# A change to a kernel

A Trainium2 kernel in Tile for eight cores. Each change is traced through the code before it is run; then its result is given, and at the end why.

## The inputs

From the reference program:

~~~python
kernel_name = 'mk_seq_postln_d2_jaxref_r4_bee1ac'
~~~

The reference program's inputs, by name, type and shape, before any split over the cores:

~~~text
L0_attn_x: bfloat16 [4, 1024, 512]
L0_attn_wq: bfloat16 [512, 512]
L0_attn_wk: bfloat16 [512, 512]
L0_attn_wv: bfloat16 [512, 512]
L0_attn_wo: bfloat16 [512, 512]
L0_attn_bo: bfloat16 [512]
L0_ffn_W1: bfloat16 [2048, 512]
L0_ffn_b1: bfloat16 [2048]
L0_ffn_W2: bfloat16 [512, 2048]
L0_ffn_b2: bfloat16 [512]
L1_attn_Wq: bfloat16 [512, 512]
L1_attn_bq: bfloat16 [512]
L1_attn_Wk: bfloat16 [512, 512]
L1_attn_bk: bfloat16 [512]
L1_attn_Wv: bfloat16 [512, 512]
L1_attn_bv: bfloat16 [512]
L1_attn_Wo: bfloat16 [512, 512]
L1_attn_bo: bfloat16 [512]
L1_ffn_W0: bfloat16 [2048, 512]
L1_ffn_bias0: bfloat16 [2048]
L1_ffn_W1: bfloat16 [512, 2048]
L1_ffn_bias1: bfloat16 [512]
~~~

## The kernel

This version passes the check below.

~~~python
import math
import numpy as np
from concourse import mybir, bass, bass_isa
from concourse.libnrt import get_dma_mask_from_physical, PhysicalAddress, logical_to_physical_core_id
F32 = mybir.dt.float32
BF = mybir.dt.bfloat16
FP16 = mybir.dt.float16
ALU = mybir.AluOpType
AF = mybir.ActivationFunctionType
AX = mybir.AxisListType
GROUPS = [list(range(8))]
ALL8 = ("core_a", "core_b", "hbm")
def input_shard_spec():
    return {
        "L0_attn_x": (("core_a", "core_b"), None, None),
        "L0_attn_wq": (None, "hbm"),
        "L0_attn_wk": (None, "hbm"),
        "L0_attn_wv": (None, "hbm"),
        "L0_ffn_W1": (ALL8, None),
        "L0_ffn_W2": (None, ALL8),
        "L1_attn_Wq": (ALL8, None),
        "L1_attn_Wk": (ALL8, None),
        "L1_attn_Wv": (ALL8, None),
        "L1_attn_Wo": (ALL8, None),
        "L1_ffn_W0": (ALL8, None),
        "L1_ffn_W1": (None, ALL8),
    }
class Peers:
    def __init__(self, tc):
        self.tc = tc
    def arms(self):
        return self.tc.SwitchCoreId([mybir.EngineType.Pool], n=128)
    @staticmethod
    def target(arm, rank):
        d = logical_to_physical_core_id(
            arm.logical - arm.logical % 8 + rank, arm.node_id_4, trn_type="TRN2")
        mask = get_dma_mask_from_physical(int(arm) % 128, d)
        return PhysicalAddress.from_phys(d), mask
    @staticmethod
    def incoming(arm, ranks):
        n = 0
        base = arm.logical - arm.logical % 8
        for r in ranks:
            s = logical_to_physical_core_id(base + r, arm.node_id_4, trn_type="TRN2")
            d = logical_to_physical_core_id(arm.logical, arm.node_id_4, trn_type="TRN2")
            n += bin(get_dma_mask_from_physical(s, d)).count("1")
        return n
def kernel(tc, ins, outs):
    nc = tc.nc
    out = outs[0]
    pid = nc.partition_id()
    half = pid % 2
    PE, ACT, DVE, POOL, SP = nc.tensor, nc.scalar, nc.vector, nc.gpsimd, nc.sync
    SCALE = 1.0 / math.sqrt(32.0)
    MAGIC = 12582912.0
    peers = Peers(tc)
    decay = np.exp(-np.arange(1024, dtype=np.float64) / 1024.0)
    dk = decay.reshape(2, 2, 2, 128).transpose(1, 3, 0, 2).reshape(2, 128, 4)
    dec_dram = nc.inline_tensor(
        np.ascontiguousarray(np.concatenate([dk, 1e-6 / dk], axis=2).astype(np.float32)), name="decay_tab")
    eye = np.eye(128, dtype=np.float32)
    bf = mybir.dt.np(BF)
    eyeb_dram = nc.inline_tensor(eye.astype(bf), name="eyeb_tab")
    cm = np.where(np.arange(128)[:, None] <= np.arange(128)[None, :], 3.0e38, 0.0)
    cm_dram = nc.inline_tensor(cm.astype(bf), name="cmask_tab")
    bm = np.zeros((128, 132), dtype=np.float32)
    for j in range(4):
        bm[j * 32:(j + 1) * 32, j * 32:(j + 1) * 32] = 1.0
        bm[j * 32:(j + 1) * 32, 128 + j] = 1.0
    f32_dram = nc.inline_tensor(np.ascontiguousarray(np.concatenate([eye, bm, bm], axis=1)), name="f32_tab")
    with tc.sbuf_pool(name="const", bufs=1) as cst, \
         tc.sbuf_pool(name="wts", bufs=1) as wp, \
         tc.manual_schedule(engines={mybir.EngineType.PE, mybir.EngineType.Activation, mybir.EngineType.DVE}):
        at_cm = tc.sbuf_pool(name="attn", bufs=1)
        at = at_cm.__enter__()
        pool = {}
        ps_cm = tc.psum_pool(name="ps1", bufs=1)
        pool["p"] = ps_cm.__enter__()
        bufs = {"s": 3, "a": 1, "m": 1}
        def psS(shape, dt, name):
            return pool["p"].tile(shape, dt, tag="s", bufs=bufs["s"], name=name)
        def psA(shape, dt, name):
            return pool["p"].tile(shape, dt, tag="a", bufs=bufs["a"], name=name)
        def psM(shape, dt, name):
            return pool["p"].tile(shape, dt, tag="m", bufs=bufs["m"], name=name)
        xin = at.tile([128, 8, 512], BF, name="xin")
        xd = ins["L0_attn_x"]
        def load_x(eng, t0, n):
            eng.dma_start(out=xin[:, t0:t0 + n, :],
                          in_=xd[0, t0 * 128:(t0 + n) * 128, :].rearrange("(t p) d -> p t d", p=128))
        wq = at.tile([128, 4, 256], BF, name="wq")
        wk = at.tile([128, 4, 256], BF, name="wk")
        wv = at.tile([128, 4, 256], BF, name="wv")
        w1n = at.tile([128, 2, 512], BF, name="w1n")
        w2n = at.tile([128, 4, 256], BF, name="w2n")
        qkn = wp.tile([128, 512], BF, name="qkn")
        von = wp.tile([128, 512], BF, name="von")
        f0n = wp.tile([128, 2, 512], BF, name="f0n")
        f1n = wp.tile([128, 4, 256], BF, name="f1n")
        identb = cst.tile([128, 128], BF, name="identb")
        cmask = cst.tile([128, 128], BF, name="cmask")
        f32t = cst.tile([128, 392], F32, name="f32t")
        identf = f32t[:, 0:128]
        bmask = f32t[:, 128:392].rearrange("p (a b) -> p a b", a=2)
        def load_c(eng, tl, nm):
            eng.dma_start(out=tl[:], in_=ins[nm][:, :].rearrange("(c p) d -> p c d", p=128))
        load_x(SP, 0, 2)
        ACT.dma_start(out=identb[:], in_=eyeb_dram[:, :])
        load_c(ACT, wk, "L0_attn_wk")
        load_c(SP, wq, "L0_attn_wq")
        load_c(ACT, w1n, "L0_ffn_W1")
        load_x(SP, 2, 2)
        load_c(ACT, w2n, "L0_ffn_W2")
        load_c(SP, wv, "L0_attn_wv")
        SP.dma_start(out=cmask[:], in_=cm_dram[:, :])
        SP.dma_start(out=f32t[:], in_=f32_dram[:, :])
        load_x(SP, 4, 2)
        load_x(SP, 6, 2)
        SP.dma_start(out=qkn[0:64, :], in_=ins["L1_attn_Wq"][:, :])
        SP.dma_start(out=qkn[64:128, :], in_=ins["L1_attn_Wk"][:, :])
        SP.dma_start(out=von[0:64, :], in_=ins["L1_attn_Wv"][:, :])
        SP.dma_start(out=von[64:128, :], in_=ins["L1_attn_Wo"][:, :])
        load_c(SP, f0n, "L1_ffn_W0")
        load_c(SP, f1n, "L1_ffn_W1")
        bst = cst.tile([36, 128], BF, name="bstage")
        SP.dma_start(out=bst[0:16, :], in_=ins["L0_ffn_b1"][:].rearrange("(c p) -> c p", p=128))
        SP.dma_start(out=bst[16:32, :], in_=ins["L1_ffn_bias0"][:].rearrange("(c p) -> c p", p=128))
        SP.dma_start(out=bst[32:36, :], in_=ins["L1_attn_bq"][:].rearrange("(c p) -> c p", p=128))
        wo = wp.tile([128, 4, 512], BF, name="wo")
        wod = ins["L0_attn_wo"]
        SP.dma_start(out=wo[:, 0:2, :], in_=wod[bass.ds(half * 256, 256), :].rearrange("(c p) d -> p c d", p=128))
        SP.dma_start(out=wo[:, 2:4, :], in_=wod[bass.ds(256 - half * 256, 256), :].rearrange("(c p) d -> p c d", p=128))
        xown = wp.tile([128, 4, 512], BF, name="xown")
        for q in range(2):
            SP.dma_start(out=xown[:, 2 * q:2 * q + 2, :],
                         in_=xd[0, bass.ds(half * 256 + q * 512, 256), :].rearrange("(t p) d -> p t d", p=128))
        brow = cst.tile([1, 5, 512], BF, name="brow")
        for i, nm in enumerate(("L0_attn_bo", "L1_attn_bk", "L1_attn_bv", "L1_attn_bo", "L1_ffn_bias1")):
            SP.dma_start(out=brow[:, i, :], in_=ins[nm][None, :])
        b2bc = cst.tile([128, 512], BF, name="b2bc")
        SP.dma_start(out=b2bc[:], in_=ins["L0_ffn_b2"][:].partition_broadcast(128))
        dtab = cst.tile([128, 8], F32, name="dtab")
        SP.dma_start(out=dtab[:], in_=dec_dram[bass.ds(half, 1), :, :].rearrange("o p c -> (o p) c"))
        ACT.preload_act_table_set("natural_log_exp_and_others")
        ones = cst.tile([128, 512], BF, name="ones")
        DVE.memset(ones[:], 1.0)
        zeros = cst.tile([1, 32], BF, name="zeros")
        DVE.memset(zeros[:], 0.0)
        onesf = cst.tile([128, 128], F32, name="onesf")
        DVE.memset(onesf[:], 1.0)
        epsc = cst.tile([128, 3], F32, name="epsc")
        DVE.memset(epsc[:, 0:1], 1e-5)
        DVE.memset(epsc[:, 1:2], MAGIC)
        DVE.memset(epsc[:, 2:3], -0.5)
        def warm(n):
            pw = psS([128, 512], F32, "warm")
            for _ in range(n):
                PE.matmul(pw[:], lhsT=ones[:, 0:128], rhs=ones[:], start=True, stop=True)
        warm(7)
        xT = at.tile([128, 4, 1024], BF, name="xT")
        KQ = at.tile([128, 2, 2, 1024], BF, name="KQ")
        V = at.tile([128, 8, 256], BF, name="V")
        def make_xT(ch, eng):
            pt = psM([128, 4, 2, 128], BF, "xtp")
            for t in range(2):
                for c in range(4):
                    PE.transpose(pt[:, c, t, :], xin[:, 2 * ch + t, c * 128:(c + 1) * 128], identb[:])
            eng(xT[:, :, ch * 256:(ch + 1) * 256], pt[:].rearrange("p c t w -> p c (t w)"))
        part = {}
        def proj_KQ(g, ch, k, eng=None, psX=psM):
            if k == 0:
                part["kq"] = psX([128, 2, 256], F32, "projT")
            ps = part["kq"]
            for c in range(4):
                PE.matmul(ps[:, k, :], lhsT=(wk, wq)[k][:, c, g * 128:(g + 1) * 128],
                          rhs=xT[:, c, ch * 256:(ch + 1) * 256], start=(c == 0), stop=(c == 3))
            if k:
                (eng or DVE.tensor_copy)(KQ[:, g, :, ch * 256:(ch + 1) * 256], ps[:])
        def proj_V(ch, t, eng=None):
            if t == 0:
                part["v"] = psM([128, 2, 256], F32, "projV")
            ps = part["v"]
            for c in range(4):
                PE.matmul(ps[:, t, :], lhsT=xT[:, c, (2 * ch + t) * 128:(2 * ch + t + 1) * 128],
                          rhs=wv[:, c, :], start=(c == 0), stop=(c == 3))
            if t:
                (eng or DVE.tensor_copy)(V[:, 2 * ch:2 * ch + 2, :], ps[:])
        def gather(dst, src, stream):
            with tc.collective(replica_groups=GROUPS, stream=stream, shared_outs=[dst[:]], sems=1) as cc:
                inc = cc.remote_dma_broadcast_einops(dst[:], src[:], remote_sem=cc.sems[0], repeat="R p f -> S p R f")
                cc.wait_inc(cc.sems[0], inc, acquire=[dst[:]])
        am = cst.tile([128, 2], F32, name="am")
        amg = cst.tile([128, 8, 2], F32, name="amg")
        dl = cst.tile([128, 2], F32, name="dl")
        dl2 = cst.tile([128, 2], F32, name="dl2")
        dlb = cst.tile([128, 4], F32, name="dlb")
        sh1 = wp.tile([128, 2048], BF, name="sh1")
        sh2 = wp.tile([128, 1024], BF, name="sh2")
        WF = wp.tile([128, 8, 2048], BF, name="WF")
        WA = wp.tile([128, 8, 1024], BF, name="WA")
        T = [at.tile([128, 1024], BF, name="T%d" % i) for i in range(2)]
        wflat = [w1n[:].rearrange("p a b -> p (a b)"), w2n[:].rearrange("p a b -> p (a b)")]
        cp = cst.tile([128, 4], F32, name="cp")
        cnts = cst.tile([1, 4], F32, name="cnts")
        cng = cst.tile([1, 8, 4], F32, name="cng")
        al = cst.tile([1, 4], F32, name="al")
        aln = cst.tile([1, 2, 2], F32, name="aln")
        alb = cst.tile([128, 4], F32, name="alb")
        bcolf = cst.tile([128, 36], F32, name="bcolf")
        def absmax(i):
            DVE.tensor_reduce(am[:, i:i + 1], wflat[i], axis=AX.X, op=ALU.max, apply_absolute_value=True)
        scr = cst.tile([128, 4], F32, name="scr")
        POOL.memset(scr[:], 1.0)
        def pool_pow(after):
            POOL.tensor_scalar(scr[0:1, 0:1], after, 0.0, 1.0, op0=ALU.mult, op1=ALU.add)
            POOL.tensor_tensor(scr[0:1, 1:2], scr[0:1, 0:1], epsc[0:1, 2:3], op=ALU.pow)
        def pool_reduce(after):
            POOL.tensor_scalar(scr[:, 2:3], after, 0.0, None, op0=ALU.mult)
            POOL.partition_all_reduce(scr[:, 3:4], scr[:, 2:3], 128, bass_isa.ReduceOp.max)
        def absmax_send():
            gather(amg, am, "amax")
        def thresholds():
            DVE.tensor_reduce(dl[:], amg[:].rearrange("p r k -> p k r"), axis=AX.X, op=ALU.max)
            POOL.partition_all_reduce(dl2[:], dl[:], 128, bass_isa.ReduceOp.max)
            pool_pow(dl2[0:1, 0:1])
            DVE.tensor_scalar(dlb[:, 0:2], dl2[:], 0.05, None, op0=ALU.mult)
            DVE.tensor_scalar(dlb[:, 2:4], dl2[:], -0.05, None, op0=ALU.mult)
        def ternarize(i):
            A = at.tile([128, 1024], BF, name="mA", tag="mA")
            B = at.tile([128, 1024], BF, name="mB", tag="mB")
            DVE.tensor_scalar(A[:], wflat[i], dlb[:, i:i + 1], None, op0=ALU.is_gt)
            DVE.tensor_scalar(B[:], wflat[i], dlb[:, 2 + i:3 + i], None, op0=ALU.is_lt)
            DVE.tensor_tensor(T[i][:], A[:], B[:], op=ALU.subtract)
        def trans_block(dst_aps, src_aps, eng=None):
            pt = psM([128, len(src_aps), 128], BF, "wtp")
            for j, s in enumerate(src_aps):
                PE.transpose(pt[:, j, :], s, identb[:])
            (eng or DVE.tensor_copy)(dst_aps, pt[:])
        def wf1():
            trans_block(sh1[:, 0:1024].rearrange("p (c k) -> p c k", c=8),
                        [T[0][:, h * 512 + c * 128:h * 512 + (c + 1) * 128] for c in range(4) for h in range(2)])
        def wf2():
            trans_block(sh1[:, 1024:2048].rearrange("p (h k) -> p h k", h=8),
                        [T[1][:, o * 256 + h * 128:o * 256 + (h + 1) * 128] for h in range(2) for o in range(4)])
            gather(WF, sh1, "wf")
        s2 = sh2[:].rearrange("p (c m) -> p c m", c=4)
        def wa1():
            trans_block(s2[:, :, 0:128], [qkn[:, c * 128:(c + 1) * 128] for c in range(4)])
        def wa2():
            trans_block(s2[:, :, 128:256], [von[:, c * 128:(c + 1) * 128] for c in range(4)])
            gather(WA, sh2, "wa")
        def wg():
            trans_block(sh3[:, 0:1024].rearrange("p (c k) -> p c k", c=8),
                        [f0n[:, h, c * 128:(c + 1) * 128] for c in range(4) for h in range(2)], ACT.copy)
            trans_block(sh3[:, 1024:2048].rearrange("p (c k) -> p c k", c=8),
                        [f1n[:, o, h * 128:(h + 1) * 128] for h in range(2) for o in range(4)], ACT.copy)
            gather(WG, sh3, "wg")
        def count(i):
            pq = psM([128, 2, 128], F32, "pq")
            for k, src in ((0, wflat[i]), (1, T[i][:])):
                for j in range(8):
                    PE.matmul(pq[:, k, :], lhsT=T[i][:, j * 128:(j + 1) * 128], rhs=src[:, j * 128:(j + 1) * 128],
                              start=(j == 0), stop=(j == 7))
            P = at.tile([128, 2, 128], F32, name="mP")
            DVE.tensor_tensor(P[:], pq[:], identf[:, None, :].to_broadcast([128, 2, 128]), op=ALU.mult)
            DVE.tensor_reduce(cp[:, 2 * i:2 * i + 2], P[:], axis=AX.X, op=ALU.add)
        def count_send():
            pc = psM([1, 4], F32, "pcnt")
            PE.matmul(pc[:], lhsT=onesf[:, 0:1], rhs=cp[:], start=True, stop=True)
            DVE.tensor_copy(cnts[:], pc[:])
            gather(cng, cnts, "cnt")
        def alphas():
            DVE.tensor_reduce(al[:], cng[:].rearrange("p r k -> p k r"), axis=AX.X, op=ALU.add)
            alv = al[:].rearrange("p (i k) -> p i k", k=2)
            DVE.tensor_scalar(aln[:, :, 1:2], alv[:, :, 1:2], 1.0, None, op0=ALU.max)
            DVE.reciprocal(aln[:, :, 1:2], aln[:, :, 1:2])
            DVE.tensor_tensor(aln[:, :, 0:1], alv[:, :, 0:1], aln[:, :, 1:2], op=ALU.mult)
        def alphas_b():
            pal = psM([128, 4], F32, "pal")
            PE.matmul(pal[:], lhsT=onesf[0:1, :], rhs=aln[:].rearrange("p i k -> p (i k)"), start=True, stop=True)
            DVE.tensor_copy(alb[:], pal[:])
        def bias_cols():
            pbc = psM([128, 36], BF, "pbc")
            PE.transpose(pbc[:], bst[:], identb[0:36, 0:36])
            DVE.tensor_copy(bcolf[:], pbc[:])
        x1 = wp.tile([128, 4, 512], FP16, name="x1")
        x1T = wp.tile([128, 4, 512], FP16, name="x1T")
        lnp = wp
        lnst = {}
        def ln_bn(src, k):
            st6 = lnp.tile([128, 6], F32, name="bst6", bufs=4)
            DVE.bn_stats(st6[:], src)
            mv = lnp.tile([128, 2], F32, name="bmv", bufs=4)
            DVE.bn_aggr(mv[:], st6[:])
            lnst[k] = [mv, lnp.tile([128, 1], F32, name="brs", bufs=4)]
        def ln_rs(k, how):
            mv, rs = lnst[k]
            if how == "lnexp":
                ACT.activation(rs[:], mv[:, 1:2], AF.Ln, bias=epsc[:, 0:1])
                ACT.activation(rs[:], rs[:], AF.Exp, scale=-0.5)
            elif how == "rsqrt":
                ACT.activation(rs[:], mv[:, 1:2], AF.Abs_reciprocal_sqrt, bias=epsc[:, 0:1])
            else:
                POOL.tensor_scalar(rs[:], mv[:, 1:2], 1e-5, None, op0=ALU.add)
                POOL.tensor_tensor(rs[:], rs[:], epsc[:, 2:3], op=ALU.pow)
        def ln_ap(dst, src, k):
            mv, rs = lnst[k]
            DVE.tensor_scalar(dst, src, mv[:, 0:1], rs[:], op0=ALU.subtract, op1=ALU.mult)
        def ln_all(dst, src, k, how):
            ln_bn(src, k)
            ln_rs(k, how)
            ln_ap(dst, src, k)
        def transp(dst, src, ident, dt, t, eng):
            pt = psM([128, 4, 128], dt, "trp")
            for c in range(4):
                PE.transpose(pt[:, c, :], src[:, c * 128:(c + 1) * 128], ident[:])
            eng(dst[:, :, t * 128:(t + 1) * 128], pt[:])
        identh = cst.tile([128, 128], FP16, name="identh")
        ctx = at.tile([128, 4, 2, 256], BF, name="ctx")
        cx = wp.tile([128, 2, 4, 256], BF, name="cx")
        def exchange_ctx(qh):
            with tc.collective(replica_groups=GROUPS, stream="ctx%d" % qh, shared_outs=[cx[:, qh, 2:4, :]], sems=1) as cc:
                for arm in peers.arms():
                    me = arm.logical % 8
                    pa, mask = peers.target(arm, me ^ 1)
                    cc.remote_dma(cx[:, qh, 2:4, :], ctx[:, 2 * qh + 1 - me % 2, :, :], remote_sem=cc.sems[0],
                                  pid=pa.pnc, routing_id=pa.rid, dma_engine_mask=mask)
                    cc.wait_inc(cc.sems[0], peers.incoming(arm, [me ^ 1]), acquire=[cx[:, qh, 2:4, :]])
            DVE.tensor_copy(cx[:, qh, 0:2, :].rearrange("p g w -> p (g w)"),
                            ctx[:, bass.ds(half + 2 * qh, 1), :, :].rearrange("p o g w -> p (o g w)"))
        wops = {}
        def wo_mm(t, parts=(0, 1)):
            q, w = t // 2, t % 2
            if 0 in parts:
                ps = wops[t] = psM([128, 512], F32, "wops")
                PE.matmul(ps[:], lhsT=ones[0:1, 0:128], rhs=brow[:, 0, :], start=True, stop=False)
                PE.matmul(ps[:], lhsT=identb[:], rhs=xown[:, t, :], start=False, stop=False)
            ps = wops[t]
            for c in [2 * z + y for z in parts for y in range(2)]:
                PE.matmul(ps[:], lhsT=cx[:, q, c, w * 128:(w + 1) * 128], rhs=wo[:, c, :], start=False, stop=(c == 3))
        steps = [(g, qc, kp) for qc in range(4) for g in range(2) for kp in range(qc + 1)]
        Pt = {}
        def scores(i):
            g, qc, kp = steps[i]
            diag = kp == qc
            wid = 384 if diag else 512
            sts = [psS([128, 2, 512], F32, "st") for hp in range(2)]
            for k in range(2):
                off = 128 if diag and k else 0
                for h in range(4):
                    r = h * 32
                    PE.matmul(sts[h // 2][:, h % 2, k * 256:k * 256 + 256 - off],
                              lhsT=KQ[r:r + 32, g, 0, (2 * kp + k) * 128:(2 * kp + k + 1) * 128],
                              rhs=KQ[r:r + 32, g, 1, qc * 256 + off:(qc + 1) * 256],
                              start=True, stop=True, tile_position=(r, 0))
            for hp in range(2):
                P = Pt[i, hp] = at.tile([128, 2, 512], BF, name="P", bufs=6)
                ACT.activation(P[:, :, 0:wid], sts[hp][:, :, 0:wid], AF.Exp, scale=SCALE)
        def causal(i):
            g, qc, kp = steps[i]
            if kp == qc:
                for hp in range(2):
                    Pv = Pt[i, hp][:].rearrange("p h (k w) -> p h k w", k=2)[:, :, :, 0:128]
                    DVE.tensor_tensor(Pv, Pv, cmask[:, None, None, :].to_broadcast([128, 2, 2, 128]), op=ALU.min)
        rng = at.tile([128, 8], F32, name="rng")
        rng1 = at.tile([128, 2], F32, name="rng1")
        unsafe = at.tile([1, 2], mybir.dt.int32, name="unsafe")
        def check_range(qh):
            DVE.tensor_reduce(rng1[:, qh:qh + 1], rng[:, 4 * qh:4 * qh + 4], axis=AX.X, op=ALU.max)
            pr = psM([1, 128], F32, "prng")
            PE.transpose(pr[:], rng1[:, qh:qh + 1], identf)
            rm = at.tile([1, 1], F32, name="rmax", bufs=2)
            DVE.tensor_reduce(rm[:], pr[:], axis=AX.X, op=ALU.max)
            DVE.tensor_scalar(unsafe[:, qh:qh + 1], rm[:], 40.0, None, op0=ALU.is_gt)
        def shifted_softmax(qh):
            flag = nc.values_load(unsafe[0:1, qh:qh + 1], min_val=0, max_val=1)
            with tc.If(flag != 0):
                pl = psM([128, 128], BF, "plow")
                PE.transpose(pl[:], cmask[:], identb[:])
                lim = at.tile([128, 896], BF, name="lim", tag="lim")
                DVE.memset(lim[:, 0:384], 1.5e38)
                DVE.memset(lim[:, 512:896], -1.5e38)
                DVE.tensor_scalar(lim[:, 384:512], pl[:], -1.5e38, None, op0=ALU.add)
                Qz = at.tile([128, 4, 128], BF, name="fbQ")
                DVE.memset(Qz[:], 0.0)
                with tc.For_i(0, 8, 1) as i:
                    shifted_block(qh, i // 2, i % 2, lim, Qz)
        KQf = KQ[:].rearrange("p g k w -> p (g k w)")
        ctxf = ctx[:].rearrange("p c g w -> p (c g w)")
        def shifted_block(qh, t, g, lim, Qz):
            nk = 4 * (qh + 1)
            Ks = at.tile([128, 1024], BF, name="fbK")
            Vs = at.tile([128, 8, 128], BF, name="fbV")
            DVE.tensor_copy(Ks[:, 0:nk * 128], KQf[:, bass.ds(g * 2048, nk * 128)])
            DVE.tensor_copy(Vs[:, 0:nk, :], V[:, 0:nk, bass.ds(g * 128, 128)])
            for h in range(4):
                DVE.tensor_copy(Qz[h * 32:h * 32 + 32, h, :],
                                KQf[h * 32:h * 32 + 32, bass.ds(g * 2048 + t * 128 + (1024 + qh * 512), 128)])
            po = psM([128, 128], F32, "sqo")
            for h in range(4):
                r = h * 32
                sq = psS([128, 2, 512], F32, "sq")
                for j in range(qh + 1):
                    PE.matmul(sq[:, j, :], lhsT=Qz[:, h, :], rhs=Ks[:, j * 512:(j + 1) * 512], start=True, stop=True)
                flat = sq[:].rearrange("p a b -> p (a b)")[:, 0:nk * 128]
                DVE.tensor_tensor(sq[:, qh, :], sq[:, qh, :], lim[:, bass.ds(384 - t * 128, 512)], op=ALU.min)
                mx = at.tile([128, 4], F32, name="fbm", bufs=2)
                DVE.tensor_reduce(mx[:, 0:1], flat, axis=AX.X, op=ALU.max)
                DVE.tensor_scalar(mx[:, 1:2], mx[:, 0:1], -SCALE, None, op0=ALU.mult)
                Pq = at.tile([128, 1024], BF, name="fbP", tag="mA")
                ACT.activation(Pq[:, 0:nk * 128], flat, AF.Exp, bias=mx[:, 1:2], scale=SCALE)
                DVE.tensor_reduce(mx[:, 2:3], Pq[:, 0:nk * 128], axis=AX.X, op=ALU.add)
                DVE.reciprocal(mx[:, 3:4], mx[:, 2:3])
                DVE.tensor_scalar(Pq[:, 0:nk * 128], Pq[:, 0:nk * 128], mx[:, 3:4], None, op0=ALU.mult)
                pt = psS([128, 8, 128], BF, "sqT")
                for j in range(nk):
                    PE.transpose(pt[:, j, :], Pq[:, j * 128:(j + 1) * 128], identb[:])
                PT = at.tile([128, 8, 128], BF, name="fbT", tag="mB")
                DVE.tensor_copy(PT[:, 0:nk, :], pt[:, 0:nk, :])
                for j in range(nk):
                    PE.matmul(po[r:r + 32, :], lhsT=Vs[:, j, r:r + 32], rhs=PT[:, j, :],
                              start=(j == 0), stop=(j == nk - 1), tile_position=(0, r))
            DVE.tensor_copy(ctxf[:, bass.ds((t // 2) * 512 + (t % 2) * 128 + g * 256 + qh * 1024, 128)], po[:])
        cur = {}
        def values(i):
            g, qc, kp = steps[i]
            diag = kp == qc
            if kp == 0:
                cur["acc"] = psA([128, 2, 256], F32, "acc")
                for h in range(4):
                    PE.matmul(cur["acc"][h * 32:(h + 1) * 32].rearrange("p a b -> p (a b)"), lhsT=zeros[0:1, :],
                              rhs=ones[0:1, :], start=True, stop=False, tile_position=(0, h * 32))
            acc = cur["acc"]
            for w in range(2):
                for k in range(2):
                    off = 128 if diag and k else 0
                    for h in range(4):
                        PE.matmul(acc[h * 32:(h + 1) * 32, w, off:256],
                                  lhsT=ones[:, 0:32] if w else V[:, 2 * kp + k, g * 128 + h * 32:g * 128 + (h + 1) * 32],
                                  rhs=Pt[i, h // 2][:, h % 2, k * 256:k * 256 + 256 - off],
                                  start=False, stop=(diag and k == 1 and w == 1), tile_position=(0, h * 32))
            if diag:
                src = at.tile([128, 2, 256], F32, name="accS", bufs=2)
                DVE.tensor_copy(src[:], acc[:])
                rec = at.tile([128, 256], F32, name="rec", bufs=2)
                lns = at.tile([128, 256], F32, name="lns", bufs=2)
                def rec_():
                    ACT.activation(lns[:], src[:, 1, :], AF.Ln)
                    ACT.activation(rec[:], lns[:], AF.Exp, scale=-1.0)
                def ctx_():
                    DVE.tensor_reduce(rng[:, 2 * qc + g:2 * qc + g + 1], lns[:], axis=AX.X, op=ALU.max,
                                      apply_absolute_value=True)
                    DVE.tensor_tensor(ctx[:, qc, g, :], src[:, 0, :], rec[:], op=ALU.mult)
                late.append((rec_, ctx_))
        dcopy, acopy = DVE.tensor_copy, ACT.copy
        def wo_out(t):
            z = at.tile([128, 512], F32, name="zS", bufs=2)
            DVE.tensor_copy(z[:], wops[t][:])
            wops[t] = z
            ln_bn(z[:], t)
        def ln_apw(t):
            ln_ap(x1[:, t, :], wops[t][:], t)
        late = []
        def U(f, *a, **k):
            return lambda: f(*a, **k)
        def kq(g, ch, eng=None, psX=psM):
            proj_KQ(g, ch, 0, eng, psX)
            proj_KQ(g, ch, 1, eng, psX)
        def vv(ch, eng=None):
            proj_V(ch, 0, eng)
            proj_V(ch, 1, eng)
        fill = {
            0: [U(vv, 0), U(kq, 1, 1), U(absmax, 0)],
            1: [U(vv, 1), U(absmax, 1)],
            2: [U(absmax_send), U(make_xT, 2, dcopy)],
            3: [U(kq, 0, 2)],
            4: [U(kq, 1, 2)],
            5: [U(vv, 2)],
            6: [U(thresholds), U(make_xT, 3, dcopy), U(ternarize, 0)],
            7: [U(bias_cols), U(kq, 0, 3), U(ternarize, 1)],
            8: [U(check_range, 0), U(shifted_softmax, 0), U(exchange_ctx, 0), U(wf1)],
            9: [U(wf2)],
            10: [U(kq, 1, 3)],
            11: [U(vv, 3)],
            12: [U(count, 0)],
            13: [U(count, 1)],
            14: [U(count_send), U(wo_mm, 0), U(wo_out, 0)],
            15: [U(wo_mm, 1), U(ln_rs, 0, "lnexp"), U(wo_out, 1), U(dcopy, identh[:], identb[:]), U(ln_apw, 0)],
            16: [U(ln_rs, 1, "lnexp"), U(ln_apw, 1), U(transp, x1T, x1[:, 0, :], identh, FP16, 0, dcopy)],
            17: [U(transp, x1T, x1[:, 1, :], identh, FP16, 1, dcopy)],
            18: [],
            19: [U(alphas)],
            20: [U(alphas_b)],
        }
        make_xT(0, dcopy)
        kq(0, 0, acopy, psS)
        kq(1, 0, dcopy, psS)
        scores(0)
        make_xT(1, dcopy)
        kq(0, 1, dcopy)
        n = len(steps)
        later = []
        for i in range(n + 1):
            if i + 1 < n:
                scores(i + 1)
            if i < n:
                causal(i)
            todo, late[:] = list(late), []
            for r_, _ in todo:
                r_()
            if i:
                values(i - 1)
            for c_ in later:
                c_()
            later = [c_ for _, c_ in todo]
            for f in fill.get(i, ()):
                f()
        for c_ in later:
            c_()
        for r_, c_ in late:
            r_()
            c_()
        check_range(1)
        shifted_softmax(1)
        exchange_ctx(1)
        at_cm.__exit__(None, None, None)
        ps_cm.__exit__(None, None, None)
        ps_cm = tc.psum_pool(name="ps2", bufs=1, reuse_waits="tile")
        pool["p"] = ps_cm.__enter__()
        bufs.update({"s": 2, "a": 2, "m": 2})
        lt_cm = tc.sbuf_pool(name="late", bufs=1, reuse_waits="tile")
        wk_ = lt_cm.__enter__()
        def xr(name, dt):
            return wk_.tile([128, 4, 512], dt, name=name)
        def xt(name, dt):
            return wk_.tile([128, 4, 512], dt, name=name, tag="xt", bufs=2)
        WF1 = WF[:, :, 0:1024].rearrange("p r (c h) -> p r c h", c=4)
        WF2 = WF[:, :, 1024:2048].rearrange("p r (h o) -> p r h o", h=2)
        hT = wk_.tile([128, 16, 512], FP16, name="hT")
        sh3 = wk_.tile([128, 2048], BF, name="sh3")
        WG = wk_.tile([128, 8, 2048], BF, name="WG")
        def ffn1(xTt, W1v, bias0, scale, hf, r2):
            ps = psS([128, 4, 256], F32, "f1ps")
            for k in range(4):
                for c in range(4):
                    PE.matmul(ps[:, k, :], lhsT=W1v[:, r2 * 2 + k // 2, c, (k % 2) * 128:(k % 2 + 1) * 128],
                              rhs=xTt[:, c, hf * 256:(hf + 1) * 256], start=(c == 0), stop=(c == 3))
            for k in range(4):
                i = r2 * 4 + k
                ACT.activation(hT[:, i, hf * 256:(hf + 1) * 256], ps[:, k, :], AF.Gelu,
                               bias=bcolf[:, bias0 + i:bias0 + i + 1], scale=scale)
        ACT.preload_act_table(AF.Gelu)
        a1 = alb[:, 0:1]
        ffn1(x1T, WF1, 0, a1, 0, 0)
        wa1()
        ffn1(x1T, WF1, 0, a1, 0, 1)
        wa2()
        wo_mm(2)
        wo_mm(3)
        ln_all(x1[:, 2, :], wops[2][:], 2, "pool")
        ffn1(x1T, WF1, 0, a1, 0, 2)
        ln_all(x1[:, 3, :], wops[3][:], 3, "pool")
        transp(x1T, x1[:, 2, :], identh, FP16, 2, dcopy)
        ffn1(x1T, WF1, 0, a1, 0, 3)
        transp(x1T, x1[:, 3, :], identh, FP16, 3, dcopy)
        pool_reduce(lnst[3][1][:])
        for r2 in range(4):
            ffn1(x1T, WF1, 0, a1, 1, r2)
        ACT.preload_act_table(AF.Abs_reciprocal_sqrt)
        y = wk_.tile([128, 4, 512], F32, name="y")
        ym = cst.tile([128, 4], F32, name="ym")
        for t in range(4):
            ps = psA([128, 512], F32, "f2ps")
            for i in range(16):
                PE.matmul(ps[:], lhsT=hT[:, i, t * 128:(t + 1) * 128], rhs=WF2[:, i // 2, i % 2, :],
                          start=(i == 0), stop=(i == 15))
            DVE.scalar_tensor_tensor(y[:, t, :], ps[:], alb[:, 2:3], b2bc[:], op0=ALU.mult, op1=ALU.add)
            DVE.tensor_reduce(ym[:, t:t + 1], y[:, t, :], axis=AX.X, op=ALU.max, apply_absolute_value=True)
        yg = cst.tile([128, 8, 4], F32, name="yg")
        gather(yg, ym, "ymax")
        yl = cst.tile([128, 1], F32, name="yl")
        DVE.tensor_reduce(yl[:], yg[:], axis=AX.XY, op=ALU.max)
        ysb = cst.tile([128, 4], F32, name="ysb")
        POOL.partition_all_reduce(ysb[:, 3:4], yl[:], 128, bass_isa.ReduceOp.max)
        ps_cm.__exit__(None, None, None)
        ps_cm = tc.psum_pool(name="ps3", bufs=1, reuse_waits="tile")
        pool["p"] = ps_cm.__enter__()
        def psK(shape, dt, name):
            return pool["p"].tile(shape, dt, tag="k", bufs=3, name=name)
        def psT(shape, dt, name):
            return pool["p"].tile(shape, dt, tag="t", bufs=2, name=name)
        def psZ(shape, dt, name):
            return pool["p"].tile(shape, dt, tag="z", bufs=3, name=name)
        def warmK(n):
            pw = psK([128, 512], F32, "warmK")
            for _ in range(n):
                PE.matmul(pw[:], lhsT=ones[:, 0:128], rhs=ones[:], start=True, stop=True)
        warmK(1)
        psM_ = psM
        psM = psT
        wg()
        zps = {}
        def z_x1(t):
            zps[t] = psZ([128, 512], F32, "zps")
            PE.matmul(zps[t][:], lhsT=identh[:], rhs=x1[:, t, :], start=True, stop=False)
        z_x1(0)
        z_x1(1)
        z_x1(2)
        warmK(8)
        DVE.tensor_scalar(ysb[:, 0:1], ysb[:, 3:4], 1.0 / 7.0, 1e-8, op0=ALU.mult, op1=ALU.add)
        DVE.reciprocal(ysb[:, 1:2], ysb[:, 0:1])
        pool_pow(ysb[0:1, 3:4])
        dhi = cst.tile([128, 128], BF, name="dhi")
        hib = cst.tile([128, 1], BF, name="hib")
        dlo = cst.tile([128, 128], BF, name="dlo")
        def diag_scale():
            DVE.tensor_scalar(dhi[:], identf, ysb[:, 0:1], None, op0=ALU.mult)
            DVE.tensor_copy(hib[:], ysb[:, 0:1])
            DVE.tensor_tensor(ysb[:, 2:3], ysb[:, 0:1], hib[:], op=ALU.subtract)
            DVE.tensor_scalar(dlo[:], identf, ysb[:, 2:3], None, op0=ALU.mult)
        x2, x2T = xr("x2", BF), xt("x2T", BF)
        WAv = WA[:].rearrange("p r (c m) -> p r c m", c=4)
        Kr = wk_.tile([128, 4, 512], BF, name="Kr")
        Vr = wk_.tile([128, 4, 4, 132], BF, name="Vr")
        POOL.memset(Vr[:, :, :, 128:132], 1.0)
        qts = {}
        def q_act(t):
            yt = y[:, t, :]
            ACT.activation(yt, yt, AF.Identity, bias=epsc[:, 1:2], scale=ysb[:, 1:2])
        def q_dve(t):
            qt = qts[t] = wk_.tile([128, 512], BF, name="qt", bufs=4)
            DVE.tensor_scalar(qt[:], y[:, t, :], MAGIC, 7.0, op0=ALU.subtract, op1=ALU.min)
            DVE.tensor_scalar(qt[:], qt[:], -7.0, None, op0=ALU.max)
        def z_q(t):
            PE.matmul(zps[t][:], lhsT=dhi[:], rhs=qts[t][:], start=False, stop=False)
            PE.matmul(zps[t][:], lhsT=dlo[:], rhs=qts[t][:], start=False, stop=True)
        kvps = {}
        def kv(t, k):
            ps = kvps[t, k] = psK([128, 512], F32, "kvps")
            b0, m0 = ((1, 64), (2, 128))[k]
            PE.matmul(ps[:], lhsT=ones[0:1, 0:128], rhs=brow[:, b0, :], start=True, stop=False)
            for c in range(4):
                PE.matmul(ps[:], lhsT=x2T[:, c, t * 128:(t + 1) * 128],
                          rhs=WAv[:, :, c, m0:m0 + 64], start=False, stop=(c == 3))
        def k_out(t):
            ACT.activation(Kr[:, t, :], kvps[t, 0][:], AF.Relu, scale=dtab[:, t:t + 1])
        def v_out(t):
            DVE.tensor_copy(Vr[:, t, :, 0:128], kvps[t, 1][:].rearrange("p (m k) -> p m k", m=4))
        def x2_T(t):
            transp(x2T, x2[:, t, :], identb, BF, t, acopy)
        def bn(t):
            ln_bn(zps[t][:], t)
            ln_rs(t, "rsqrt")
        def ap(t):
            ln_ap(x2[:, t, :], zps[t][:], t)
        q_act(0)
        q_act(1)
        q_act(2)
        diag_scale()
        q_dve(0)
        z_q(0)
        q_dve(1)
        z_q(1)
        bn(0)
        q_act(3)
        q_dve(2)
        ap(0)
        z_q(2)
        warmK(1)
        bn(1)
        x2_T(0)
        z_x1(3)
        warmK(2)
        q_dve(3)
        ap(1)
        kv(0, 0)
        bn(2)
        x2_T(1)
        z_q(3)
        k_out(0)
        ap(2)
        kv(0, 1)
        kv(1, 0)
        bn(3)
        x2_T(2)
        k_out(1)
        v_out(0)
        ap(3)
        kv(1, 1)
        kv(2, 0)
        x2_T(3)
        k_out(2)
        v_out(1)
        kv(2, 1)
        v_out(2)
        kv(3, 0)
        k_out(3)
        kv(3, 1)
        v_out(3)
        QTl = wk_.tile([128, 4, 512], BF, name="QTl")
        def q_proj(m):
            ps = psK([128, 512], F32, "qps")
            for c in range(4):
                for k in range(2):
                    PE.matmul(ps[k * 64:(k + 1) * 64, :], lhsT=WAv[:, 2 * m + k, c, 0:64], rhs=x2T[:, c, :],
                              start=(c == 0), stop=(c == 3), tile_position=(0, k * 64))
            ACT.activation(QTl[:, m, :], ps[:], AF.Relu, bias=bcolf[:, 32 + m:33 + m])
        q_proj(0)
        kvp = wk_.tile([128, 4, 132], F32, name="kvp")
        for mp in range(2):
            pk = psZ([128, 2, 132], F32, "pk")
            for mm in range(2):
                m = mp * 2 + mm
                for t in range(4):
                    PE.matmul(pk[:, mm, :], lhsT=Kr[:, t, m * 128:(m + 1) * 128], rhs=Vr[:, t, m, :],
                              start=(t == 0), stop=(t == 3))
            DVE.tensor_tensor(kvp[:, mp * 2:mp * 2 + 2, :], pk[:], bmask, op=ALU.mult)
        kvr = wk_.tile([128, 4, 132], F32, name="kvr")
        with tc.collective(replica_groups=GROUPS, stream="kv", shared_outs=[kvr[:]], sems=1) as cc:
            for arm in peers.arms():
                me = arm.logical % 8
                pa, mask = peers.target(arm, me ^ 1)
                cc.remote_dma(kvr[:], kvp[:], remote_sem=cc.sems[0],
                              pid=pa.pnc, routing_id=pa.rid, dma_engine_mask=mask)
                cc.wait_inc(cc.sems[0], peers.incoming(arm, [me ^ 1]), acquire=[kvr[:]])
        for m in range(1, 4):
            q_proj(m)
        warmK(2)
        kvb = wk_.tile([128, 4, 132], BF, name="kvb")
        DVE.tensor_tensor(kvb[:], kvp[:], kvr[:], op=ALU.add)
        aoT = xt("aoT", BF)
        x3, x3T = xr("x3", FP16), xt("x3T", FP16)
        pd = psT([128, 4, 16], F32, "dps")
        for t in range(4):
            for m in range(4):
                PE.matmul(pd[:, t, m * 4:(m + 1) * 4], lhsT=QTl[:, m, t * 128:(t + 1) * 128],
                          rhs=kvb[:, m, 128:132], start=True, stop=True)
        npss = []
        for t in range(4):
            ps = (psZ if t == 3 else psK)([128, 512], F32, "nps")
            npss.append(ps)
            for m in range(4):
                PE.matmul(ps[:, m * 128:(m + 1) * 128], lhsT=QTl[:, m, t * 128:(t + 1) * 128],
                          rhs=kvb[:, m, 0:128], start=True, stop=True)
        rd = wk_.tile([128, 4, 16, 1], F32, name="rd")
        DVE.tensor_tensor(rd[:, :, :, 0], pd[:], dtab[:, 4:8, None].to_broadcast([128, 4, 16]), op=ALU.add)
        DVE.reciprocal(rd[:, :, :, 0], rd[:, :, :, 0])
        aos = []
        for t in range(4):
            ao = wk_.tile([128, 16, 32], BF, name="ao", bufs=4)
            DVE.tensor_tensor(ao[:], npss[t][:].rearrange("p (h k) -> p h k", k=32),
                              rd[:, t].to_broadcast([128, 16, 32]), op=ALU.mult)
            aos.append(ao)
        pos = {}
        def ao_T(t):
            transp(aoT, aos[t][:].rearrange("p h k -> p (h k)"), identb, BF, t, acopy)
        def lwo_a(t):
            po = pos[t] = psZ([128, 512], F32, "lwo")
            PE.matmul(po[:], lhsT=ones[0:1, 0:128], rhs=brow[:, 3, :], start=True, stop=False)
            PE.matmul(po[:], lhsT=identb[:], rhs=x2[:, t, :], start=False, stop=False)
        def lwo_b(t):
            for c in range(4):
                PE.matmul(pos[t][:], lhsT=aoT[:, c, t * 128:(t + 1) * 128], rhs=WAv[:, :, c, 192:256],
                          start=False, stop=(c == 3))
        def bn3(t, how):
            ln_bn(pos[t][:], t)
            ln_rs(t, how)
        def ap3(t):
            ln_ap(x3[:, t, :], pos[t][:], t)
        WG1 = WG[:, :, 0:1024].rearrange("p r (c h) -> p r c h", c=4)
        WG2 = WG[:, :, 1024:2048].rearrange("p r (h o) -> p r h o", h=2)
        lwo_a(0)
        lwo_a(1)
        ao_T(0)
        warmK(1)
        ao_T(1)
        lwo_b(0)
        ao_T(2)
        lwo_b(1)
        bn3(0, "rsqrt")
        ao_T(3)
        lwo_a(2)
        lwo_b(2)
        ap3(0)
        bn3(1, "rsqrt")
        ap3(1)
        transp(x3T, x3[:, 0, :], identh, FP16, 0, acopy)
        bn3(2, "pool")
        lwo_a(3)
        lwo_b(3)
        transp(x3T, x3[:, 1, :], identh, FP16, 1, acopy)
        ap3(2)
        bn3(3, "pool")
        ap3(3)
        ACT.preload_act_table(AF.Gelu)
        ps_cm.__exit__(None, None, None)
        ps_cm = tc.psum_pool(name="ps4", bufs=1, reuse_waits="tile")
        pool["p"] = ps_cm.__enter__()
        psM = psM_
        ffn1(x3T, WG1, 16, 1.0, 0, 0)
        transp(x3T, x3[:, 2, :], identh, FP16, 2, dcopy)
        ffn1(x3T, WG1, 16, 1.0, 0, 1)
        transp(x3T, x3[:, 3, :], identh, FP16, 3, dcopy)
        ffn1(x3T, WG1, 16, 1.0, 0, 2)
        ffn1(x3T, WG1, 16, 1.0, 0, 3)
        for r2 in range(4):
            ffn1(x3T, WG1, 16, 1.0, 1, r2)
        ACT.preload_act_table(AF.Abs_reciprocal_sqrt)
        x4 = xr("x4", BF)
        fw = WF[:].rearrange("p (t a) d -> p t (a d)", t=4)
        for t in range(4):
            ps = psA([128, 512], F32, "g2ps")
            PE.matmul(ps[:], lhsT=ones[0:1, 0:128], rhs=brow[:, 4, :], start=True, stop=False)
            PE.matmul(ps[:], lhsT=identh[:], rhs=x3[:, t, :], start=False, stop=False)
            for i in range(16):
                PE.matmul(ps[:], lhsT=hT[:, i, t * 128:(t + 1) * 128], rhs=WG2[:, i // 2, i % 2, :],
                          start=False, stop=(i == 15))
            ln_all(x4[:, t, :], ps[:], t, "rsqrt")
            ft = fw[:, t, :].rearrange("p (r d) -> p r d", r=8)
            r0 = (t // 2) * 512 + (t % 2) * 128
            with tc.collective(replica_groups=GROUPS, stream="out%d" % t, shared_outs=[fw[:, t, :]], sems=1) as cc:
                for arm in tc.SwitchCoreId([mybir.EngineType.Pool, mybir.EngineType.SP], n=128):
                    me = arm.logical % 8
                    if me:
                        pa, mask = peers.target(arm, 0)
                        cc.remote_dma(ft[:, me, :], x4[:, t, :], remote_sem=cc.sems[0],
                                      pid=pa.pnc, routing_id=pa.rid, dma_engine_mask=mask)
                    else:
                        SP.dma_start(out=out[0, r0:r0 + 128, :], in_=x4[:, t, :])
                        cc.wait_entry_barrier(synchronizes=[fw[:, t, :]])
                        cc.wait_inc(cc.sems[0], peers.incoming(arm, range(1, 8)), acquire=[fw[:, t, :]])
                        SP.dma_start(out=out[1:4, r0:r0 + 128, :].rearrange("b w d -> w b d"), in_=ft[:, 2:8:2, :])
                        SP.dma_start(out=out[0:4, r0 + 256:r0 + 384, :].rearrange("b w d -> w b d"), in_=ft[:, 1:8:2, :])
        lt_cm.__exit__(None, None, None)
        ps_cm.__exit__(None, None, None)
~~~

## The check

Each version is built for the chip and then run in the instruction-level simulator with its race detector on. The run must end, and the outputs must be finite and agree with the reference within bounds. A version can fail by a data race, a semaphore race, a deadlock, NaN or inf, wrong values, a read of memory that it has not written, or a refusal by the build. The simulator fills memory that was never written with NaN and refuses most reads of bytes that still belong to an earlier tile. Tile gives a tile its slot at its first write; tiles of one tag take their slots in the order in which the code first writes them, while other ready work may be reordered; a deadlock over slots is found when the kernel is built.

## Change 1, to the kernel above

~~~diff
--- before.py
+++ after.py
@@ -316,6 +316,24 @@
                 PE.transpose(pt[:, c, :], src[:, c * 128:(c + 1) * 128], ident[:])
             eng(dst[:, :, t * 128:(t + 1) * 128], pt[:])
         identh = cst.tile([128, 128], FP16, name="identh")
+        WF1 = WF[:, :, 0:1024].rearrange("p r (c h) -> p r c h", c=4)
+        WF2 = WF[:, :, 1024:2048].rearrange("p r (h o) -> p r h o", h=2)
+        hT = wp.tile([128, 16, 512], FP16, name="hT")
+        f1 = {}
+        def ffn1_mm(xTt, W1v, hf, r2):
+            ps = f1[hf, r2] = psS([128, 4, 256], F32, "f1ps")
+            for k in range(4):
+                for c in range(4):
+                    PE.matmul(ps[:, k, :], lhsT=W1v[:, r2 * 2 + k // 2, c, (k % 2) * 128:(k % 2 + 1) * 128],
+                              rhs=xTt[:, c, hf * 256:(hf + 1) * 256], start=(c == 0), stop=(c == 3))
+        def ffn1_act(bias0, scale, hf, r2):
+            for k in range(4):
+                i = r2 * 4 + k
+                ACT.activation(hT[:, i, hf * 256:(hf + 1) * 256], f1[hf, r2][:, k, :], AF.Gelu,
+                               bias=bcolf[:, bias0 + i:bias0 + i + 1], scale=scale)
+        def ffn1(xTt, W1v, bias0, scale, hf, r2):
+            ffn1_mm(xTt, W1v, hf, r2)
+            ffn1_act(bias0, scale, hf, r2)
         ctx = at.tile([128, 4, 2, 256], BF, name="ctx")
         cx = wp.tile([128, 2, 4, 256], BF, name="cx")
         def exchange_ctx(qh):
@@ -365,8 +383,9 @@
         rng = at.tile([128, 8], F32, name="rng")
         rng1 = at.tile([128, 2], F32, name="rng1")
         unsafe = at.tile([1, 2], mybir.dt.int32, name="unsafe")
-        def check_range(qh):
+        def check_a(qh):
             DVE.tensor_reduce(rng1[:, qh:qh + 1], rng[:, 4 * qh:4 * qh + 4], axis=AX.X, op=ALU.max)
+        def check_b(qh):
             pr = psM([1, 128], F32, "prng")
             PE.transpose(pr[:], rng1[:, qh:qh + 1], identf)
             rm = at.tile([1, 1], F32, name="rmax", bufs=2)
@@ -385,6 +404,8 @@
                 DVE.memset(Qz[:], 0.0)
                 with tc.For_i(0, 8, 1) as i:
                     shifted_block(qh, i // 2, i % 2, lim, Qz)
+                if qh:
+                    ACT.preload_act_table(AF.Gelu)
         KQf = KQ[:].rearrange("p g k w -> p (g k w)")
         ctxf = ctx[:].rearrange("p c g w -> p (c g w)")
         def shifted_block(qh, t, g, lim, Qz):
@@ -478,9 +499,9 @@
             5: [U(vv, 2)],
             6: [U(thresholds), U(make_xT, 3, dcopy), U(ternarize, 0)],
             7: [U(bias_cols), U(kq, 0, 3), U(ternarize, 1)],
-            8: [U(check_range, 0), U(shifted_softmax, 0), U(exchange_ctx, 0), U(wf1)],
-            9: [U(wf2)],
-            10: [U(kq, 1, 3)],
+            8: [U(check_a, 0), U(wf1)],
+            9: [U(check_b, 0), U(kq, 1, 3)],
+            10: [U(shifted_softmax, 0), U(exchange_ctx, 0), U(wf2)],
             11: [U(vv, 3)],
             12: [U(count, 0)],
             13: [U(count, 1)],
@@ -488,9 +509,9 @@
             15: [U(wo_mm, 1), U(ln_rs, 0, "lnexp"), U(wo_out, 1), U(dcopy, identh[:], identb[:]), U(ln_apw, 0)],
             16: [U(ln_rs, 1, "lnexp"), U(ln_apw, 1), U(transp, x1T, x1[:, 0, :], identh, FP16, 0, dcopy)],
             17: [U(transp, x1T, x1[:, 1, :], identh, FP16, 1, dcopy)],
-            18: [],
-            19: [U(alphas)],
-            20: [U(alphas_b)],
+            18: [U(alphas)],
+            19: [U(ffn1_mm, x1T, WF1, 0, 0), U(alphas_b)],
+            20: [U(ffn1_mm, x1T, WF1, 0, 1)],
         }
         make_xT(0, dcopy)
         kq(0, 0, acopy, psS)
@@ -520,9 +541,14 @@
         for r_, c_ in late:
             r_()
             c_()
-        check_range(1)
+        check_a(1)
+        check_b(1)
+        a1 = alb[:, 0:1]
+        ACT.preload_act_table(AF.Gelu)
+        ffn1_act(0, a1, 0, 0)
         shifted_softmax(1)
         exchange_ctx(1)
+        ffn1_act(0, a1, 0, 1)
         at_cm.__exit__(None, None, None)
         ps_cm.__exit__(None, None, None)
         ps_cm = tc.psum_pool(name="ps2", bufs=1, reuse_waits="tile")
@@ -534,26 +560,9 @@
             return wk_.tile([128, 4, 512], dt, name=name)
         def xt(name, dt):
             return wk_.tile([128, 4, 512], dt, name=name, tag="xt", bufs=2)
-        WF1 = WF[:, :, 0:1024].rearrange("p r (c h) -> p r c h", c=4)
-        WF2 = WF[:, :, 1024:2048].rearrange("p r (h o) -> p r h o", h=2)
-        hT = wk_.tile([128, 16, 512], FP16, name="hT")
         sh3 = wk_.tile([128, 2048], BF, name="sh3")
         WG = wk_.tile([128, 8, 2048], BF, name="WG")
-        def ffn1(xTt, W1v, bias0, scale, hf, r2):
-            ps = psS([128, 4, 256], F32, "f1ps")
-            for k in range(4):
-                for c in range(4):
-                    PE.matmul(ps[:, k, :], lhsT=W1v[:, r2 * 2 + k // 2, c, (k % 2) * 128:(k % 2 + 1) * 128],
-                              rhs=xTt[:, c, hf * 256:(hf + 1) * 256], start=(c == 0), stop=(c == 3))
-            for k in range(4):
-                i = r2 * 4 + k
-                ACT.activation(hT[:, i, hf * 256:(hf + 1) * 256], ps[:, k, :], AF.Gelu,
-                               bias=bcolf[:, bias0 + i:bias0 + i + 1], scale=scale)
-        ACT.preload_act_table(AF.Gelu)
-        a1 = alb[:, 0:1]
-        ffn1(x1T, WF1, 0, a1, 0, 0)
         wa1()
-        ffn1(x1T, WF1, 0, a1, 0, 1)
         wa2()
         wo_mm(2)
         wo_mm(3)
~~~

### Trace

1. Hunks in order.
   - Hunk 1: `WF1`, `WF2` and `ffn1` move up. `hT` moves from pool `late` to pool `wts`. `ffn1` splits into `ffn1_mm` (psS tile, tag "s") and `ffn1_act`, linked by dict `f1`.
   - Hunk 2: `check_range` splits into `check_a` (DVE) and `check_b` (PE, tag "m").
   - Hunk 3: for `qh` = 1, a Gelu preload is added inside the If.
   - Hunk 4: fills 8 to 10 are reordered (`check_b`, `shifted_softmax`, `exchange_ctx`, `wf2`, `kq(1,3)`).
   - Hunk 5: `alphas` goes to 18, `ffn1_mm(…,0,0)` and `alphas_b` to 19, `ffn1_mm(…,0,1)` to 20.
   - Hunk 6: after the loop come `check_a(1)`, `check_b(1)`, the Gelu preload, `ffn1_act(0,0)`, the If, the exchange, then `ffn1_act(0,1)`.
   - Hunk 7: the old definitions and the two early `ffn1` calls go.

2. Does `hT` still fit beside the attention pool? It is 16·512·2 = 16384 B per partition.
   - `wts`: qkn, von, f0n, f1n 6144; wo, xown 8192; sh1, sh2 6144; WF 32768; WA 16384; x1, x1T 8192; cx 4096; the LN tiles, padded to 32 B, 384; hT 16384. Sum 98688.
   - `const` comes to about 11840, of which brow is 5120 and f32t 1568.
   - `attn`: xin 8192, wq/wk/wv 6144, w1n/w2n 4096, xT 8192, KQ 8192, V 4096, T 4096, mA/mB 4096, mP 1024, ctx 4096, P 12288, small range tiles 160, lim 1792, fbQ 1024, fbK/fbV 4096, fbm 64, accS 4096, rec/lns 4096, zS 4096. Sum 83936.
   - Total 194464 B. The Trainium skill's SBUF size table leaves about 208 KiB (212992 B) usable, so about 18 KiB remain. The late pool loses 16 KiB, so that phase does not grow.

3. Names. `ffn1_mm` uses `psS`, `PE` and `f1`; `ffn1_act` uses `hT` and `bcolf`. All exist before their first call. `a1 = alb[:, 0:1]` is set before `ffn1_act(0, a1, 0, 0)`, and the later `ffn1(x1T, WF1, 0, a1, …)` still finds it. `sh3` and `WG` stay in `late`, allocated before `wg()` runs. Every call of `check_range` is replaced.

4. Does the range check still see all of `rng`? There are 2+4+6+8 = 20 steps; qc = 1 ends at step 5.
   - `values(5)` runs at i = 6, its `rec_` at 7, and its `ctx_` in `later` at 8, before that trip's fill. `check_a(0)` at 8 reads columns 0..3 after it.
   - `check_b(0)` at 9 writes `unsafe`; `values_load` reads it at 10.
   - For the second half, the `late` loop runs the last `rec_`/`ctx_` before `check_a(1)`. The order holds in both halves.

5. Does delaying the If and exchange to 10 overtake a reader? `shifted_softmax(0)` rewrites `ctx` for qc 0 and 1, and `exchange_ctx(0)` reads it directly after. The first reader of `cx[:,0]` is `wo_mm(0)` at 14. The fallback's `mA`/`mB` tiles follow the ternarize uses at 6 and 7. The collective order stays amax, ctx0, wf, cnt. `wf1` at 8 and `wf2` at 10 both precede the gather in `wf2`. Step 16 is the first to use group 1 of qc 3, and `scores(16)` is written at i = 15; `kq(1,3)` at 9 is earlier, and its input `make_xT(3)` ran at 6.

6. Inputs of the early matmuls. `x1T` columns 0..255 come from `transp` at 16 and 17. WF is acquired by the gather at 10. `alphas` at 18 needs the cnt gather sent at 14. At 19 PE issues `ffn1_mm`, then `alphas_b`, whose matmul needs only DVE's earlier `aln`. `alb` is written before `ffn1_act` reads it as scale. No PE wait points at a later PE instruction.

7. PSUM slots. ps1 has tag "s" with three 4 KiB tiles (6 banks), plus one bank each for "a" and "m": 8 banks. An `f1ps` tile is 4·256·4 = 4096 B, the same two banks.
   - `scores(19)` is written at i = 18 and takes two slots; the third held step 18's second tile, whose Exp is already issued. `ffn1_mm(0,0)` takes a slot at 19, `ffn1_mm(0,1)` at 20 after an earlier Exp. No `scores` call follows.
   - Within a bank two k groups run one after the other, so the second `start=True` clears bits only after the first sum is complete.

8. Can the fallback deadlock on "s"? `f1[0,0]` is read before the If, `f1[0,1]` only after it. Inside, `sq` and `sqT` need "s" slots while one is held outside. Two remain: the slot released by `ffn1_act(0,0)` and the one of the last `st`. `sq` is last read by the Exp, before `sqT` is first written. If slots were handed out in strict rotation, a tile inside would land on the held slot and wait on an ACT instruction behind the If. Slots come from a free pool, so the two free ones serve all 32 head passes. This is the riskiest spot.

9. Activation tables. Gelu is loaded before `ffn1_act(0,0)`, after the last `rec_` Ln/Exp. Exp inside the If needs another set; the Trainium skill's ScalarE page says a back-end pass puts a load before each activation that needs one. The added `ACT.preload_act_table(AF.Gelu)` restores Gelu when the branch is taken; when not taken, Gelu stays loaded. The next two LN calls after that use "pool". How the builder merges table state after an If is not shown.

10. Pool exits. `ffn1_act(0, a1, 0, 1)` precedes both `__exit__` calls, so ps1's last "s" reader is issued before ps2 takes the banks. `hT` is not in the recycled region. Its blocks 0..7 for hf 0 are written here; r2 = 2, 3 and hf 1 follow, so all 16 are written before `f2ps` reads them. The second FFN's writes to `hT` follow those reads as tracked accesses of one tile.

11. Weighing: no race, unwritten read or changed arithmetic appeared. The riskiest new access is `f1[0,1]`, held across the conditional; two remaining "s" slots from a free pool close it. The remaining doubt is slot handling in the If and table handling. The forecast is a pass.

Verdict before the run: it passes the check (chance of passing: 78 in 100).

### Result

The version deadlocked.

~~~text
concourse.bass_interp.DeadlockException: Deadlock detected!
Tile sq_1739 (needed by I-1709, BassTileConditionalBlock from kernel.py::396) is waiting for a slot of tag 's' of pool 'ps1' (bufs=3); only 1 of that tag's slots is held (by f1ps_1663), but this control-flow block can't start until as many are free as its body uses.
If the tiles on a line above must be live at the same time, raise bufs= for their tag or give some of them another tag.
Core 0, ins I-1868, BassTileSwitchBlock from kernel.py::341 deadlocked waiting for instruction I-1863, InstTensorCopy from kernel.py::444 to complete in instruction I-1868
Core 0, ins I-2125, InstTensorCopy from kernel.py::347 deadlocked waiting for instruction I-1863, InstTensorCopy from kernel.py::444 to complete in instruction I-2125
Core 0, ins I-2125, InstTensorCopy from kernel.py::347 deadlocked waiting for instruction I-1709, BassTileConditionalBlock from kernel.py::396 to start in instruction I-2125
Core 0, ins I-2126, InstActivation from kernel.py::332 deadlocked waiting for instruction I-1709, BassTileConditionalBlock from kernel.py::396 to start in instruction I-2126
Core 0, ins I-2127, InstActivation from kernel.py::332 deadlocked waiting for instruction I-2126, InstActivation from kernel.py::332 to start in instruction I-2127
Core 0, ins I-2128, InstActivation from kernel.py::332 deadlocked waiting for instruction I-2127, InstActivation from kernel.py::332 to start in instruction I-2128
Core 0, ins I-2129, InstActivation from kernels/tile_own_a2cb8ead5
~~~

## Trying a fix

The message says that `sq_1739` needs a slot of tag 's' in pool 'ps1' (bufs=3) for conditional block I-1709, the If at line 396, while `f1ps_1663` holds one. The block starts only when as many slots are free as its body uses. Two are free, so the body, whose `sq` and `sqT` tiles alternate over four heads, counts three. Trip 20 writes `f1[0,1]`, but `ffn1_act(0, a1, 0, 1)`, its only reader, stands after `shifted_softmax(1)`. The activations I-2126 to I-2128 (line 332) wait for I-1709 to start, and I-1709 waits for their tile. I-1868 (line 341) and I-2125 (line 347) only wait behind the block; the last line is cut. Step 8's two free slots are too few. A repair can read the tile before the If. Moving the call keeps both early matmul groups and the bank count.

~~~diff
--- before.py
+++ after.py
@@ -547,7 +547,7 @@
         ACT.preload_act_table(AF.Gelu)
         ffn1_act(0, a1, 0, 0)
+        ffn1_act(0, a1, 0, 1)
         shifted_softmax(1)
         exchange_ctx(1)
-        ffn1_act(0, a1, 0, 1)
         at_cm.__exit__(None, None, None)
         ps_cm.__exit__(None, None, None)
~~~

Both `f1ps` tiles now have their last reads before the second If, so all three "s" slots can become free. The first If, at trip 10, follows the Exps of step 11, and the open "a" tile is not of a tag its body uses. No space is added, and `alb`, `bcolf` and the Gelu load precede the moved call. The remaining doubt is activation table state around the If, which the deadlock may have hidden; a pass is much likelier. Chance of passing: 86 in 100.

The patched version passed the check.

The run confirms that reading `f1[0,1]` before the second If frees the build from the deadlock; the patched version was not run on a chip. The patch cures the fault. Both early matmul groups stay. It gives up the place of the second group's Gelu activations behind the If and `exchange_ctx(1)`: the block now waits for their reads. The Gelu load inside the If passed too, but no run tested that line alone.

## Why change 1 failed

A Tile If is scheduled as one unit, and the message gives the rule: it "can't start until as many are free as its body uses". Slots that the body could recycle inside do not lower that need. The starting kernel wrote no `f1ps` tile until after the second If, so nothing held tag "s" across it.

On a chip. The build stops while the instructions are being ordered, so no program exists and nothing reaches a chip.

The trace in hindsight. Step 8 went wrong. It found the right place, `f1[0,1]` held across the If with its reader behind, but closed it with "the two free ones serve all 32 head passes". That counted how many tiles must be live at one moment and assumed that the block could start with two slots and recycle them inside. No line was quoted for that. Tile schedules everything inside an If as a discrete unit, which points to its slots being needed as a whole. Listing the eight "s" tiles of the body, two for each of four heads, against three slots with one held would have put the risk on paper; the exact start rule comes from the message.

Step 6's claim that no PE wait points at a later PE instruction is not refuted: the wait that closes the cycle runs from the block to ACT instructions behind it. Step 11 repeats step 8's error. The sums in step 2 recount correctly, and the patched version passed with both early matmul groups in place.

To carry over. When a change keeps a tile live across a Tile If or loop whose body does not use it, count the slots of that tag the block's whole body uses and check that as many stay free before it starts, not merely enough to recycle. A tile whose last reader is written after the block, on an engine of the block whose order `tc.manual_schedule` fixes, keeps its slot while the block waits to start, so where too few slots stay free, move that reader before the block, give the tag more slots or give some tiles another tag.
